# Node-phase sums of squares moved from the SBUF moment buffer to a PSUM tile, with the node logarithm split in two

A Trainium2 kernel in raw Bass, reviewed for correctness before it was run.

## The reference

~~~python
import numpy as np
import jax
import jax.numpy as jnp
def _softmax(x, axis=-1):
    return jax.nn.softmax(x, axis=axis)
def _gelu(x):
    return jax.nn.gelu(x, approximate=True)
def _silu(x):
    return jax.nn.silu(x)
def _sigmoid(x):
    return jax.nn.sigmoid(x)
def _layernorm(x, axis=-1, eps=1e-05):
    m = jnp.mean(x, axis=axis, keepdims=True)
    v = jnp.var(x, axis=axis, keepdims=True)
    return (x - m) / jnp.sqrt(v + eps)
def _scatter_add(tgt, idx, src, axis=0):
    return tgt.at[idx].add(src)
def _segment_sum(src, seg, n):
    return jax.ops.segment_sum(src, seg, n)
kernel_name = 'mk_gnn_preln_d1_gnn_r32_a22cc9'
def setup_inputs(seed: int=0):
    np.random.seed(seed)
    _w = jnp.asarray
    def _rec_inputs():
        import jax
        import jax.numpy as jnp
        _gk = jax.random.key(seed)
        x = -0.000202 + 1 * jax.random.normal(jax.random.fold_in(_gk, 1), (50000, 128), jnp.float32)
        src = jax.random.randint(jax.random.fold_in(_gk, 2), (25000,), 0, 50000, jnp.int32)
        dst = jnp.minimum((50000 * jax.random.uniform(jax.random.fold_in(_gk, 3), (25000,)) ** 2.0).astype(jnp.int32), 49999)
        _o = jnp.argsort(dst, stable=True)
        src = src[_o]
        dst = dst[_o]
        edge_weight = jax.random.uniform(jax.random.fold_in(_gk, 12), (25000,), jnp.float32, 0.0, 0.999998)
        return (x, src, dst, edge_weight)
    x, src, dst, edge_weight = _rec_inputs()
    def _L0_gnn_setup():
        import jax, jax.numpy as jnp
        import numpy as np
        N, E, H = (50000, 25000, 128)
        LN_EPS = 1e-05
        def layer_norm(x, gamma, beta):
            mu = jnp.mean(x, axis=-1, keepdims=True)
            var = jnp.mean((x - mu) ** 2, axis=-1, keepdims=True)
            return (x - mu) * jax.lax.rsqrt(var + LN_EPS) * gamma + beta
        key = jax.random.key(seed)
        ks = jax.random.split(key, 8)
        sc = 1.0 / np.sqrt(2 * H)
        return {'x': jax.random.normal(ks[0], (N, H), dtype=jnp.float32), 'edge_index': jax.random.randint(ks[1], (2, E), 0, N, dtype=jnp.int64), 'edge_weights': jax.random.uniform(ks[2], (E,), dtype=jnp.float32), 'msg_w': jax.random.normal(ks[3], (2 * H, H), dtype=jnp.float32) * sc, 'msg_b': jnp.zeros((H,), jnp.float32), 'msg_g': jnp.ones((H,), jnp.float32), 'msg_beta': jnp.zeros((H,), jnp.float32), 'upd_w': jax.random.normal(ks[4], (2 * H, H), dtype=jnp.float32) * sc, 'upd_b': jnp.zeros((H,), jnp.float32), 'upd_g': jnp.ones((H,), jnp.float32), 'upd_beta': jnp.zeros((H,), jnp.float32), 'gate_w': jax.random.normal(ks[5], (H, 1), dtype=jnp.float32) / np.sqrt(H), 'gate_b': jnp.zeros((1,), jnp.float32)}
    _L0_gnn_all = _L0_gnn_setup()
    _L0_gnn_in = {k: v for k, v in _L0_gnn_all.items() if k in ('msg_w', 'msg_b', 'msg_g', 'msg_beta', 'upd_w', 'upd_b', 'upd_g', 'upd_beta', 'gate_w', 'gate_b')}
    del _L0_gnn_all
    return {'x': x, 'src': src, 'dst': dst, 'edge_weight': edge_weight, 'L0_gnn_msg_w': _L0_gnn_in['msg_w'], 'L0_gnn_msg_b': _L0_gnn_in['msg_b'], 'L0_gnn_msg_g': _L0_gnn_in['msg_g'], 'L0_gnn_msg_beta': _L0_gnn_in['msg_beta'], 'L0_gnn_upd_w': _L0_gnn_in['upd_w'], 'L0_gnn_upd_b': _L0_gnn_in['upd_b'], 'L0_gnn_upd_g': _L0_gnn_in['upd_g'], 'L0_gnn_upd_beta': _L0_gnn_in['upd_beta'], 'L0_gnn_gate_w': _L0_gnn_in['gate_w'], 'L0_gnn_gate_b': _L0_gnn_in['gate_b']}
def reference(x, src, dst, edge_weight, L0_gnn_msg_w, L0_gnn_msg_b, L0_gnn_msg_g, L0_gnn_msg_beta, L0_gnn_upd_w, L0_gnn_upd_b, L0_gnn_upd_g, L0_gnn_upd_beta, L0_gnn_gate_w, L0_gnn_gate_b):
    import jax
    import jax.numpy as jnp
    def _L0_gnn_ref(x, edge_index, edge_weights, msg_w, msg_b, msg_g, msg_beta, upd_w, upd_b, upd_g, upd_beta, gate_w, gate_b):
        import jax, jax.numpy as jnp
        import numpy as np
        N, E, H = (50000, 25000, 128)
        LN_EPS = 1e-05
        def layer_norm(x, gamma, beta):
            mu = jnp.mean(x, axis=-1, keepdims=True)
            var = jnp.mean((x - mu) ** 2, axis=-1, keepdims=True)
            return (x - mu) * jax.lax.rsqrt(var + LN_EPS) * gamma + beta
        num_nodes = x.shape[0]
        src, dst = (edge_index[0], edge_index[1])
        em = jnp.concatenate([x[src], x[dst]], axis=-1)
        em = jax.nn.relu(layer_norm(em @ msg_w + msg_b, msg_g, msg_beta))
        em = em * edge_weights[:, None]
        msgs = jax.ops.segment_sum(em, dst, num_segments=num_nodes)
        counts = jax.ops.segment_sum(jnp.ones((src.shape[0], 1), x.dtype), dst, num_segments=num_nodes)
        valid = (counts > 0).astype(x.dtype)
        messages = msgs / (counts + 1e-08) * valid
        gate = jax.nn.sigmoid(x @ gate_w + gate_b)
        combined = jnp.concatenate([x, messages], axis=-1)
        h_new = jax.nn.relu(layer_norm(combined @ upd_w + upd_b, upd_g, upd_beta))
        return gate * h_new + (1.0 - gate) * x
    edge_index = jnp.stack([src, dst])
    h = jnp.maximum(_layernorm(x, axis=-1), 0.0)
    x = x + _L0_gnn_ref(h, edge_index, edge_weight, L0_gnn_msg_w, L0_gnn_msg_b, L0_gnn_msg_g, L0_gnn_msg_beta, L0_gnn_upd_w, L0_gnn_upd_b, L0_gnn_upd_g, L0_gnn_upd_beta, L0_gnn_gate_w, L0_gnn_gate_b)
    return x
_drawn_inputs = setup_inputs
def setup_inputs(seed=0):
    import zlib
    import numpy as np
    out = dict(_drawn_inputs(seed))
    spreads = {'L0_gnn_msg_b': (0.0, 0.659),
     'L0_gnn_msg_g': (1.0, 0.6),
     'L0_gnn_msg_beta': (0.0, 0.8),
     'L0_gnn_upd_b': (0.0, 0.1),
     'L0_gnn_upd_g': (1.0, 0.2),
     'L0_gnn_upd_beta': (0.0, 0.276)}
    factors = {}
    for name, (base, spread) in spreads.items():
        noise = np.random.default_rng([zlib.crc32(name.encode()), seed]).standard_normal(out[name].shape)
        drawn = base * np.exp(spread * noise) if base else spread * noise
        out[name] = jnp.asarray(drawn.astype(out[name].dtype))
    for name, factor in factors.items():
        out[name] = (out[name] * factor).astype(out[name].dtype)
    return out
~~~

## The kernel before

This version passed the check below.

Parts that the change does not touch are left out, as marked.

~~~python
from contextlib import ExitStack
import concourse.bass as bass
from concourse import mybir
N, E, H = 50000, 25000, 128
P = 128
G = 4
NG = -(-N // (P * G))
LAST_BASE = N - P * G
J = 196
EG = J // G
EPAD = P * J
FULL = E // J
REST = E - FULL * J
WIDE = 96
RING = 32
EARLY = 5
AHEAD = 7
REFILLED = 36
STAGED = 14
DIRECT = EG - STAGED
EPS = 1e-5
FAR = float(1 << 20)
TINY = 1e-30
NO_NODE = 1 << 17
EUN = 8
XS = 8
# ... lines 27 to 29 left out
ALU, ACT, AX = mybir.AluOpType, mybir.ActivationFunctionType, mybir.AxisListType
class Group:
# ... lines 32 to 35 left out
    def times(self, c, d=0):
        return c * self.at + d if self.turn is None else self.turn * (c * self.un) + (c * self.at + d)
    def rounds(self, c, d=0, ring=4):
        a = c * (self.at // ring) + d
        return a if self.turn is None else self.turn * (c * self.un // ring) + a
class Steps:
    def __init__(self, sem, per):
# ... lines 43 to 51 left out
    def after(self, eng, g, n=None):
        eng.wait_ge(self.sem, g.times(self.per, self.per if n is None else n))
def run_steps(eng, step, n_groups, skew, lead, un, first=0, beside=None, until=None):
    turns = ((n_groups - 1 if until is None else until) - lead) // un
    stop = lead + turns * un
    for s in range(first, lead):
# ... lines 58 to 75 left out
def build(nc, x, src, dst, edge_weight, msg_w, msg_b, msg_g, msg_beta, upd_w, upd_b, upd_g, upd_beta,
# ... lines 77 to 79 left out
    with ctx:
        def sb(name, shape, dt=f32):
            return ctx.enter_context(nc.sbuf_tensor(name, shape, dt))
        def sem(name):
            return ctx.enter_context(nc.semaphore(name))
        def sem4(name):
            return [sem(f"{name}{i}") for i in range(4)]
        sums_dram = nc.dram_tensor("running_sums", (EPAD, H), f32).ap()
        sorted_dram = nc.dram_tensor("sorted_edges", (EPAD, 4), i32).ap()
        staged_dram = nc.dram_tensor("staged_target_rows", (STAGED * P, G * H), f32).ap()
# ... lines 90 to 99 left out
        xload = sb("xload", [P, XS, G, H])
        junk = sb("junk", [P, 2, G, H], bf16)
        w_all = sb("w_all", [P, 4, H])
        w_u1 = sb("w_u1", [P, H + 1])
# ... lines 104 to 108 left out
        ones = hrow[:, 0, 0, :]
        below, above = (junk[:, 0, :, :].rearrange("p k h -> p (k h)").bitcast(f32)[:, i * H:(i + 1) * H] for i in range(2))
        bias = hrow[0:1, 1:3, :, :].rearrange("p a b h -> p (a b h)")[:, 0:3 * (2 * H + 1)].rearrange(
            "p (c h) -> p c h", c=3)
        bias_sum = sb("bias_sum", [1, 2])
# ... lines 114 to 119 left out
        st = sb("st", [P, 4, 2 * G, 6])
        mv = sb("mv", [P, 4, 16, 2])
        lnv = sb("lnv", [P, 4, 16])
        rs = sb("rs", [P, 4, 16])
        s_dif = sb("s_dif", [P, 2 * G])
# ... lines 125 to 143 left out
        flag_i = sb("flag_i", [1, 1], i32)
        eps_col = sb("eps_col", [P, 1])
        prep = acc[:, :, :, :].rearrange("p a b c -> p (a b c)")
        def pre(i, n=J):
# ... lines 148 to 158 left out
        TAIL_SLOT = EG - RING
# ... lines 160 to 168 left out
        pt = ctx.enter_context(nc.psum_tensor("pt", [P, 2, G * H], f32))
        pm = ctx.enter_context(nc.psum_tensor("pm", [P, G, H], f32))
        pa = ctx.enter_context(nc.psum_tensor("pa", [P, G * H], f32))
        py = ctx.enter_context(nc.psum_tensor("py", [P, 2, G, 2 * H], f32))
# ... lines 173 to 200 left out
        common = {
# ... lines 202 to 205 left out
            "gamma": 1, "beta": 1,
            "ln": 1, "rstd": 1,
            "h": 1,
            "ht": 1,
            "post": 1,
            "relu": 1,
            "final": 1,
            "flip": 1,
            "upd": 1,
        }
        nd = stages("node", common)
        tl = stages("tail", common)
        tl.update(stages("tail", {"msg": 1, "sum": 1, "aflip": 1, "at": 1}))
        ed = stages("edge", {**common, "stats": 4, "h": 2, "ht": 1, "flip": 2,
                             "gamma_m": 1,
                             "gate": 2,
                             "rest": 1,
                             "msgw": 1,
                             "sum": G,
                             "square_m": 1,
                             "at": 1,
                             "msg": 1,
                             "aflip": 1})
        def rows4(v):
            return v.rearrange("p (k h) -> p k h", h=H)
        def slot(g, part, n=G):
            a = (g.at % RING) * 2 * G * H + part * G * H
            return rows4(ring[:, a:a + n * H])
        def one_mark(L, eng, g, ins):
            L.begin(eng, g)
            L.mark(ins)
        def row_stats(L, g, rows, at):
            for m in range(rows.shape[1]):
                last = nc.vector.bn_stats(st[:, g.at % 4, at + m, :], rows[:, m, :])
            return last
        def aggregate(L, g, n):
            for m in range(n):
                last = nc.vector.bn_aggr(mv[:, (g.at + 1) % 4, m, :], st[:, g.at % 4, m, :])
            L.mark(last)
        def moment(L, g, n, which):
            s4 = (g.at + 1) % 4
            v = st[:, g.at % 4, 0:n, :]
            if which == 0:
                nc.vector.tensor_tensor(mv[:, s4, 0:n, 0], v[:, :, 1], v[:, :, 4], ALU.add)
                nc.vector.tensor_tensor(s_dif[:, 0:n], v[:, :, 1], v[:, :, 4], ALU.subtract)
                L.mark(nc.vector.tensor_tensor(s_var[:, 0:n], v[:, :, 2], v[:, :, 5], ALU.add))
            elif which == 1:
                L.mark(nc.vector.tensor_tensor(s_dif[:, 0:n], s_dif[:, 0:n], s_dif[:, 0:n], ALU.mult))
            else:
                L.mark(nc.vector.scalar_tensor_tensor(mv[:, s4, 0:n, 1], s_dif[:, 0:n], H / 4, s_var[:, 0:n],
                                                      ALU.mult, ALU.add))
        def logs(act, d, s, k, scale=1.0):
            one_mark(d["ln"], act, s, nc.scalar.activation(lnv[:, s.at % 4, 0:k], mv[:, s.at % 4, 0:k, 1], ACT.Ln,
                                                           bias=eps_col[:, :], scale=scale))
        def rstds(act, d, s, k):
            act.wait_ge(d["ln"].sem, s.times(1, 1))
            one_mark(d["rstd"], act, s, nc.scalar.activation(rs[:, s.at % 4, 0:k], lnv[:, s.at % 4, 0:k], ACT.Exp,
                                                             scale=-0.5))
        def minus_mean(dve, d, g, n, factor=-1.0):
            d["rstd"].after(dve, g.back(-1))
            s4 = (g.at + 1) % 4
            one_mark(d["nb"], dve, g, nc.vector.scalar_tensor_tensor(
                nb[:, s4, 0:n], mv[:, s4, 0:n, 0], factor, rs[:, s4, 0:n], ALU.mult, ALU.mult))
        def h_rows(g, dest, rows, at):
            s4 = (g.at + 1) % 4
            for m in range(rows.shape[1]):
                last = nc.scalar.activation(dest[:, m, :], rows[:, m, :], ACT.Relu, bias=nb[:, s4, at + m:at + m + 1],
                                            scale=rs[:, s4, at + m:at + m + 1])
            return last
        def squares(prod, slot, at, n=G, j=0, scale=float(H) ** -0.5):
            for k in range(n):
                last = nc.scalar.activation(junk[:, j, k, :], prod[:, k, 0:H], ACT.Square, scale=scale,
                                            accum_out=mv[:, slot, at + k, 1:2])
            return last
        def post(act, d, g, slot, at, n=G, scale=float(H) ** -0.5):
            d["upd"].after(act, g)
            squares(py[:, g.at % 2], slot, at, n, 0, scale)
            one_mark(d["post"], act, g, nc.scalar.activation(ge[:, g.at % 2, 0:n], py[:, g.at % 2, 0:n, H], ACT.Exp,
                                                             scale=-1.0))
        def gates(act, g, which):
            L, b = ed["gate"], g.at % 4
            if which == 0:
                ed["post"].after(act, g)
                L.begin(act, g)
                L.mark(nc.scalar.activation(e1[:, b, :], ge[:, g.at % 2, :], ACT.Ln, bias=1.0))
            else:
                L.wait()
                L.mark(nc.scalar.activation(gt[:, b, :], e1[:, b, :], ACT.Exp, scale=-1.0))
        def gated_relu(act, d, g, n=G, first=0, done=True):
            if first == 0:
                d["beta"].after(act, g)
            for k in range(first, n):
                last = nc.scalar.activation(t_buf[:, g.at % 4, k, :], t_buf[:, g.at % 4, k, :], ACT.Relu,
                                            scale=gt[:, g.at % 4, k:k + 1])
            if done:
                one_mark(d["relu"], act, g, last)
        def gain(dve, d, g, which, n=G):
            L, b = d["gain"], g.at % 4
            if which == 0:
                d["post"].after(dve, g)
                L.begin(dve, g)
                L.mark(nc.vector.tensor_scalar(e1[:, b, 0:n], ge[:, g.at % 2, 0:n], 1.0, None, ALU.add))
            elif which == 1:
                L.wait()
                L.mark(nc.vector.reciprocal(gt[:, b, 0:n], e1[:, b, 0:n]))
            else:
                L.wait()
                L.mark(nc.vector.tensor_scalar(omg[:, b, 0:n], gt[:, b, 0:n], -1.0, 1.0, ALU.mult, ALU.add))
        def mix_row(g, k, h, xr, dest):
            return nc.vector.scalar_tensor_tensor(dest[:, k, :], h[:, k, :], omg[:, g.at % 4, k:k + 1], xr[:, k, :],
                                                  ALU.mult, ALU.add)
        def over_rows(v, n=G):
            return v[:, :].unsqueeze(1).to_broadcast([P, n, H])
        def by_std(t, prod, slot, at, row, op=ALU.mult, n=G, before_last=None):
            for k in range(n):
                if k == n - 1 and before_last is not None:
                    before_last()
                last = nc.vector.scalar_tensor_tensor(t[:, k, :], prod[:, k, 0:H], rs[:, slot, at + k:at + k + 1],
                                                      row[:, :], ALU.mult, op)
            return last
        def beta(dve, d, g, t, by, n=G):
            d["gamma"].after(dve, g)
# ... lines 328 to 334 left out
        def _(sp):
# ... lines 336 to 342 left out
            def base(g):
                return LAST_BASE if g.turn is None and g.at == NG - 1 else g.times(P * G)
            def rows(t, g):
                b = base(g)
                v = t[b:b + P * G, :] if g.turn is None else t[bass.ds(b, P * G), :]
                return v.rearrange("(p k) h -> p k h", k=G)
            def node_step(s):
# ... lines 350 to 374 left out
            def edge_step(g):
                ed["sum"].after(sp, g)
                c = g.times(G)
                v = sums_v[:, c:c + G, :] if g.turn is None else sums_v[:, bass.ds(c, G), :]
                sp.dma_start(v, acc[:, g.at % 4]).then_inc(s_sums[g.at % 4], 16)
                i = g.at - 3 - (DIRECT - RING)
                if g.turn is None and 0 <= i < STAGED:
# ... lines 382 to 385 left out
                    if i >= 4:
                        sp.wait_ge(s_reload[i % 4], 16 * (i // 4))
                    sp.dma_start(slot(Group(q), 1), staged_dram[i * P:(i + 1) * P, :].rearrange("p (k h) -> p k h", k=G)
                                 ).then_inc(s_reload[i % 4], 16)
            run_steps(sp, edge_step, EG, 0, DIRECT - RING + 3 + STAGED, 4)
# ... lines 391 to 396 left out
        def _(pool):
            nc.gpsimd.memset(ones[:, :], 1.0)
            nc.gpsimd.memset(eps_col[:, :], EPS)
            nc.gpsimd.memset(ones3[:, :], 1.0)
            nc.gpsimd.iota(tidx[:, 2:3], [[0, 1]], base=0, channel_multiplier=J).then_inc(s_const, 1)
# ... lines 402 to 429 left out
            def gather(dest, rows, idx, s):
                pool.indirect_dma_start(out=dest, out_offset=None, in_=rows,
                                        in_offset=bass.IndirectOffsetOnAxis(ap=idx, axis=0),
                                        **(if_tail if rows is x else {})).then_inc(s, 16)
            def scatter(rows, idx, s):
                pool.indirect_dma_start(out=out, out_offset=bass.IndirectOffsetOnAxis(ap=idx, axis=0),
                                        in_=rows, in_offset=None, **if_tail).then_inc(s, 16)
            def gather_src(g, k):
                if k == 0 and g >= 4:
                    pool.wait_ge(s_gsrc[g % 4], G * 16 * (g // 4))
                c = g * G + k
                gather(slot(Group(g), 0)[:, k, :], x, src_i[:, c:c + 1], s_gsrc[g % 4])
            def gather_dst(g, k):
                if k == 0 and g >= 4:
                    pool.wait_ge(s_gdst[g % 4], G * 16 * (g // 4))
                c = g * G + k
                gather(slot(Group(g), 1)[:, k, :], x, gidx[:, c:c + 1], s_gdst[g % 4])
            pool.wait_ge(s_prep, BORDERS2)
            pool.wait_ge(s_e, 6 * 16)
# ... lines 449 to 452 left out
            prefetch = [(part, g, k) for g in range(RING)
                        for part in ((gather_dst,) if g < EARLY else (gather_src, gather_dst)) for k in range(G)]
            total, done, bounced = len(prefetch) + STAGED * G, 0, 0
            for g in range(NG):
# ... lines 457 to 473 left out
            refills = [(part, g, k) for g in range(RING, EG)
                       for part in (((gather_src,) if g >= RING + AHEAD else ()) + ((gather_dst,) if g < DIRECT else ()))
                       for k in range(G)]
            for i in range(4):
# ... lines 478 to 480 left out
            for g in range(EG):
# ... lines 482 to 491 left out
                for part, q, k in refills[refilled:upto]:
                    if k == 0 and part is gather_src:
                        ed["h"].after(pool, Group(q - RING), 1)
                    elif k == 0:
                        ed["mix"].after(pool, Group(q - RING))
                    assert q - RING <= g + (AHEAD if part is gather_src else 0)
                    part(q, k)
                refilled = upto
# ... lines 500 to 505 left out
        def _(dve):
# ... lines 507 to 514 left out
            nc.vector.memset(cont[:, :], 0.0)
            nc.vector.memset(mv[:, :, :, :], 1.0)
            link(nc.vector.memset(ones_j, 1.0))
            dve.wait_ge(s_dst, 3 * 16)
            dve.wait_ge(s_const, 2)
            def node_rows(s):
# ... lines 521 to 524 left out
                if new:
                    dve.wait_ge(s_x[s.at % XS], s.rounds(16, 16, XS))
                    L = nd["stats"]
# ... lines 528 to 539 left out
                if fin:
# ... lines 541 to 543 left out
                    one_mark(nd["gamma"], dve, g, by_std(t_buf[:, g.at % 4], py[:, g.at % 2], s.at % 4, G, g_upd, ALU.mult, G,
                                                         L.wait if new else None))
                elif new:
                    L.wait()
# ... lines 548 to 581 left out
            with dve.If(unordered > 0):
                fall = [0]
                def flink(ins, n=None):
                    fall[0] += 1
                    ins.then_inc(s_fall, 1)
                    dve.wait_ge(s_fall, fall[0] if n is None else n)
                nc.vector.memset(keys[:, E:EPAD], float(NO_NODE))
                nc.vector.memset(rec[:, :], 0)
# ... lines 590 to 593 left out
                with dve.Fori(0, J) as t:
                    d = dst_f[:, bass.ds(t, 1)]
                    for m in range(2):
                        nc.vector.tensor_scalar(smaller[:, m * half:(m + 1) * half], keys[:, m * half:(m + 1) * half], d, None,
                                                ALU.is_lt, ALU.add, accum_out=col[:, 4 + m:5 + m])
                    nc.vector.scalar_tensor_tensor(scr, key_cols[:, :, bass.ds(t, 1)].rearrange("p q a -> p (q a)"), d,
                                                   above[:, :], ALU.is_equal, ALU.mult,
                                                   accum_out=col[:, 6:7]).then_inc(s_fall, 1)
                    dve.wait_ge(s_fall, t * 3 + 2)
                    nc.vector.tensor_scalar(key_cols[:, :, bass.ds(t, 1)], key_cols[:, :, bass.ds(t, 1)], 0.5, None,
# ... lines 604 to 623 left out
            minus_mean(dve, nd, Group(0), G)
            nc.vector.tensor_scalar(gidx[:, :], dst_f, float(N - 1), None, ALU.min)
            link(nc.vector.tensor_tensor(cont[:, 1:J], dst_f[:, 1:J], dst_f[:, 0:J - 1], ALU.is_equal))
            assert prep_n[0] == TARGETS, prep_n
            nc.vector.tensor_tensor_scan(run_f, cont[:, 0:J], ones_j, 0.0, ALU.mult, ALU.add)
            dve.wait_ge(s_w, 11 * 16)
            nc.vector.tensor_scalar(sign[:, :], g_msg[:, :], 0.0, 2.0, ALU.is_ge, ALU.mult)
            nc.vector.reduce_sum(bias_sum[0:1, 0:2], bias[0:1, 0, 0:2 * H].rearrange("p (a h) -> p a h", a=2), AX.X)
            nc.vector.scalar_tensor_tensor(size_col[:, :], size_col[:, :], -1.0, size_col[:, :], ALU.mult, ALU.max)
            link(nc.vector.reduce_sum(wmean[:, :], w_all[:, :, :], AX.X))
# ... lines 634 to 636 left out
            link(nc.vector.tensor_scalar(wmean[:, :], wmean[:, :], 1.0 / H, None, ALU.mult))
            nc.vector.scalar_tensor_tensor(bias[0:1, 0, 0:H], bias[0:1, 0, 0:H], bias_sum[0:1, 0:1], sign[0:1, :],
                                           ALU.subtract, ALU.mult)
            link(nc.vector.tensor_scalar(bias[0:1, 0, H:2 * H], bias[0:1, 0, H:2 * H], bias_sum[0:1, 1:2], None,
                                         ALU.subtract))
            nc.vector.tensor_scalar(w_u1[:, 0:H], w_all[:, 2, :], wmean[:, 2:3], None, ALU.subtract)
            link(nc.vector.tensor_copy(bias_b[0:1, 0, :], bias[0:1, 0, :]))
            link(nc.vector.tensor_tensor(bias[0:1, 1, :], bias[0:1, 0, :], bias_b[0:1, 0, :], ALU.subtract))
            link(nc.vector.tensor_copy(bias_b[0:1, 1, :], bias[0:1, 1, :]))
            link(nc.vector.tensor_tensor(bias[0:1, 2, :], bias[0:1, 1, :], bias_b[0:1, 1, :], ALU.subtract))
            nc.vector.tensor_copy(bias_b[0:1, 2, :], bias[0:1, 2, :]).then_inc(s_bsplit, 1)
            dve.wait_ge(s_bsplit, 1)
            assert prep_n[0] == WEIGHTS, prep_n
# ... lines 650 to 677 left out
            def edge_step(s, node=None):
# ... lines 679 to 685 left out
                def mix_early(upto):
                    for k in range(early, upto):
                        mix_row(g, k, h_dst[:, (g.at + NG) % XS], slot(g, 1), o[:, g.at % 4])
                    return upto
                drained = fin and s.at >= EG
# ... lines 691 to 700 left out
                if new:
                    dve.wait_ge(s_gsrc[s.at % 4], s.rounds(G * 16, G * 16))
                    L = ed["stats"]
                    row_stats(L, s, slot(s, 0), 0)
                if live(s.back(1), EG):
                    minus_mean(dve, ed, s.back(1), 2 * G, -0.5)
                q = s.back(3)
                if live(q, EG):
# ... lines 709 to 711 left out
                    one_mark(ed["gamma_m"], dve, q, by_std(acc[:, q.at % 4], pm, s.at % 4, 2 * G, be_msg, ALU.add))
                if node is not None:
                    node_rows(node)
                if fin:
                    ed["rstd"].after(dve, s)
                    one_mark(ed["gamma"], dve, g, by_std(t_buf[:, g.at % 4], py[:, g.at % 2], s.at % 4, 3 * G, g_upd))
                    beta(dve, ed, g, t_buf[:, g.at % 4], be_upd)
                if new:
                    L.begin(dve, s)
                    if s.at >= DIRECT:
                        dve.wait_ge(s_reload[(s.at - DIRECT) % 4], 16 * ((s.at - DIRECT) // 4) + 16)
                    else:
                        dve.wait_ge(s_gdst[s.at % 4], s.rounds(G * 16, G * 16))
                    L.mark(row_stats(L, s, slot(s, 1), G))
                if live(q, EG):
                    weights = cont_wb[:, q.at * 2 * G + G:(q.at + 1) * 2 * G]
                    ed["gamma_m"].after(dve, q)
                    one_mark(ed["msgw"], dve, q, nc.vector.scalar_tensor_tensor(
                        acc[:, q.at % 4], acc[:, q.at % 4], 0.0, weights.unsqueeze(2).to_broadcast([P, G, H]),
                        ALU.max, ALU.mult))
                if node is not None:
                    node_sum(node)
                if fin and not drained:
                    ed["rest"].after(dve, g)
                    if beyond(g, 4):
                        dve.wait_ge(s_scat[g.at % 4], g.rounds(16 * G))
                    else:
                        dve.wait_ge(s_st[g.at], 16 * len(range(g.at, NG, 4)))
                if summing:
                    ed["msgw"].after(dve, m)
                    before = acc[:, (m.at - 1) % 4, G - 1, :]
                    S = ed["sum"]
                    S.begin(dve, m)
                for k in range(G):
# ... lines 746 to 751 left out
                    if fin and k >= early:
                        last = mix_row(g, k, h_dst[:, (g.at + NG) % XS], slot(g, 1), o[:, g.at % 4])
                    if new and k in (0, 2):
                        L.wait()
# ... lines 756 to 761 left out
                if s.turn is None and s.at == 0:
# ... lines 763 to 765 left out
                    link(nc.vector.scalar_tensor_tensor(cnt, is_last, col[:, 13:14], cnt, ALU.mult, ALU.add))
                    nc.vector.tensor_scalar(col[:, 16:17], col[:, 10:11], float(J), None, ALU.is_equal)
                    link(nc.vector.tensor_scalar(cnt, cnt, -1.0, None, ALU.add))
                elif s.turn is None and s.at == 1:
# ... lines 770 to 781 left out
                elif s.turn is None and s.at == 3:
# ... lines 783 to 785 left out
                    nc.vector.tensor_scalar(col[:, 20:21], col[:, 19:20], -FAR, FAR, ALU.mult, ALU.add)
                    link(nc.vector.scalar_tensor_tensor(ok, dst_f, float(N), ok, ALU.is_lt, ALU.mult))
                elif s.turn is None and s.at == 4:
                    link(nc.vector.tensor_scalar(ok, ok, -FAR, FAR, ALU.mult, ALU.add))
# ... lines 790 to 799 left out
            def tail_step(s):
                L = tl["stats"]
# ... lines 802 to 805 left out
                elif s.at == 2:
                    L.wait()
                    L.mark(nc.vector.bn_aggr(tail_mv[:, 0, :], tail_st[:, :]))
                elif s.at == 4:
                    tl["rstd"].after(dve, z)
                    one_mark(tl["nb"], dve, z, nc.vector.scalar_tensor_tensor(
                        tail_nb[:, :], tail_mv[:, 0, 0:1], -1.0, tail_rs[:, 0:1], ALU.mult, ALU.mult))
            straight_steps(edge_step, EG, 8, 6, tail_step)
            tl["msg"].after(dve, z)
            dve.wait_ge(s_tf, 16)
            one_mark(tl["sum"], dve, z, nc.vector.tensor_tensor(tail_a, pm[:, 0, :], tail_f, ALU.add))
            for k in range(3):
                gain(dve, tl, z, k, 1)
            tl["gain"].after(dve, z)
            one_mark(tl["mix"], dve, z, mix_row(z, 0, th, tx, tail_o.unsqueeze(1)))
            ed["final"].after(dve, Group(EG - 1))
            dve.wait_ge(tl["rstd"].sem, 2)
            one_mark(tl["gamma"], dve, z, nc.vector.scalar_tensor_tensor(
                t_buf[:, 0, 0, :], py[:, 0, 0, 0:H], tail_rs[:, 1:2], g_upd[:, :], ALU.mult, ALU.mult))
            beta(dve, tl, z, t_buf[:, 0, 0:1], be_upd, 1)
            final(dve, nc.vector, tl, z, tail_o.unsqueeze(1), 1)
        @block.scalar
        def _(act):
            act.dma_start(w_all[:, 0:2, :], msg_w.rearrange("(a p) h -> p a h", p=P)).then_inc(s_w, 16)
            act.dma_start(w_all[:, 2:4, :], upd_w.rearrange("(a p) h -> p a h", p=P)).then_inc(s_w, 16)
            act.dma_start(bias[0:1, 0, 0:H], msg_b.rearrange("(a h) -> a h", a=1)).then_inc(s_w, 16)
            act.dma_start(bias[0:1, 0, H:2 * H], upd_b.rearrange("(a h) -> a h", a=1)).then_inc(s_w, 16)
            act.dma_start(bias[0:1, 0, 2 * H:2 * H + 1], gate_b.rearrange("(a h) -> a h", a=1)).then_inc(s_w, 16)
            act.dma_start(w_u1[:, H:H + 1], gate_w).then_inc(s_w, 16)
            for dest, a in ((g_msg, msg_g), (be_msg, msg_beta), (g_upd, upd_g), (be_upd, upd_beta)):
                act.dma_start(dest[:, :], a.partition_broadcast(P)).then_inc(s_w, 16)
            act.dma_start(size_col[:, :], msg_g.rearrange("(h a) -> h a", a=1)).then_inc(s_w, 16)
            nc.scalar.preload_act_table_set("natural_log_exp_and_others")
            act.wait_ge(s_prep, BORDERS1)
            def evacuate(d, g, dest, source, func, stage, flip):
                d[flip].after(act, g)
                one_mark(d[stage], act, g, nc.scalar.activation(dest, source, func))
            def node_step(s):
                r = s.back(6)
                if live(r, NG):
                    gated_relu(act, nd, r, 1, done=False)
                if live(s.back(1), NG):
                    nd["stats"].after(act, s.back(1))
                if live(s.back(4), NG):
                    nd["post"].after(act, s.back(4))
                logs(act, nd, s, 2 * G)
                filling = not beyond(s, 4)
                if filling:
                    rstds(act, nd, s, 2 * G)
                g = s.back(2)
                if live(g, NG):
                    evacuate(nd, g, ht_dst[:, g.at % 4, :], pt[:, g.at % 2, :], ACT.Copy, "ht", "flip")
                if not filling:
                    rstds(act, nd, s, 2 * G)
                if live(r, NG):
                    gated_relu(act, nd, r, first=1)
                node_h(s)
                node_post(s)
            def node_h(s):
                g = s.back(1)
                if live(g, NG):
                    nd["nb"].after(act, g)
                    one_mark(nd["h"], act, g, h_rows(g, hrow[:, g.at % 4], xload[:, g.at % XS], 0))
            def node_post(s):
                if live(s.back(3), NG):
                    post(act, nd, s.back(3), (s.at + 1) % 4, G)
            def edge_step(s, node=None):
                if live(s.back(1), EG):
                    ed["stats"].after(act, s.back(1))
                if live(s.back(7), EG):
                    ed["post"].after(act, s.back(7))
                if live(s.back(3), EG):
                    ed["square_m"].after(act, s.back(3))
                logs(act, ed, s, 4 * G, 1.0 / H)
                rstds(act, ed, s, 4 * G)
                if node is not None and live(node.back(4), NG):
                    if live(node.back(1), NG):
                        nd["stats"].after(act, node.back(1))
                    nd["post"].after(act, node.back(4))
                    logs(act, nd, node, 2 * G)
                    rstds(act, nd, node, 2 * G)
                g = s.back(2)
                if live(g, EG):
                    ed["flip"].after(act, g, 1)
                    if g.turn is None and g.at == 0:
                        for b in range(2):
                            act.wait_ge(s_staged[b], 16 * STAGED // 2)
                    nc.scalar.activation(ht_src[:, g.at % 2, :], pt[:, 0, :], ACT.Copy)
                    ed["flip"].after(act, g)
                    one_mark(ed["ht"], act, g, nc.scalar.activation(ht_dst[:, (g.at + NG) % 4, :], pt[:, 1, :], ACT.Copy))
                if node is not None:
                    n = node.back(2)
                    if live(n, NG):
                        evacuate(nd, n, ht_dst[:, n.at % 4, :], pt[:, n.at % 2, :], ACT.Copy, "ht", "flip")
                    if live(node.back(6), NG):
                        gated_relu(act, nd, node.back(6))
                g = s.back(5)
                if live(g, EG):
                    evacuate(ed, g, at_[:, g.at % 2, :], pa[:, :], ACT.Copy, "at", "aflip")
                if live(s.back(6), EG):
                    post(act, ed, s.back(6), (s.at + 1) % 4, 3 * G, G, 1.0)
                g = s.back(1)
                if live(g, EG):
                    ed["nb"].after(act, g)
                    H_ = ed["h"]
                    H_.begin(act, g)
                    H_.mark(h_rows(g, hrow[:, (g.at + NG) % 4], slot(g, 0), 0))
                if node is not None:
                    node_h(node)
                if live(s.back(6), EG):
                    gates(act, s.back(6), 0)
                if live(g, EG):
                    H_.mark(h_rows(g, h_dst[:, (g.at + NG) % XS], slot(g, 1), G))
                if node is not None:
                    node_post(node)
                if live(s.back(6), EG):
                    gates(act, s.back(6), 1)
                if live(s.back(7), EG):
                    ed["gate"].after(act, s.back(7))
                    gated_relu(act, ed, s.back(7))
                if live(s.back(2), EG):
                    ed["msg"].after(act, s.back(2))
                    one_mark(ed["square_m"], act, s.back(2), squares(pm, (s.at + 1) % 4, 2 * G, G, 1, 1.0))
            run_steps(act, node_step, NG, 0, 9, 8)
            for s in range(6):
                edge_step(Group(s), Group(NG + s))
            z = Group(0)
            def tail_std(n):
                nc.scalar.activation(tail_ln[:, n:n + 1], tail_mv[:, n, 1:2], ACT.Ln, bias=eps_col[:, :]
                                     ).then_inc(tl["ln"].sem, 1)
                act.wait_ge(tl["ln"].sem, n + 1)
                nc.scalar.activation(tail_rs[:, n:n + 1], tail_ln[:, n:n + 1], ACT.Exp, scale=-0.5
                                     ).then_inc(tl["rstd"].sem, 1)
            def tail_step(s):
# ... lines 940 to 942 left out
                elif s.at == 5:
                    tl["nb"].after(act, z)
                    one_mark(tl["h"], act, z, nc.scalar.activation(tail_h, tail_x, ACT.Relu, bias=tail_nb[:, :],
                                                                   scale=tail_rs[:, 0:1]))
            straight_steps(edge_step, EG, 7, 6, tail_step)
            evacuate(tl, z, ht_dst[:, 0, 0:H], pt[:, 0, 0:H], ACT.Copy, "ht", "flip")
            evacuate(tl, z, at_[:, 1, 0:H], pa[:, 0:H], ACT.Copy, "at", "aflip")
            tl["upd"].after(act, z)
            nc.scalar.activation(junk[:, 0, 0, :], py[:, 0, 0, 0:H], ACT.Square, scale=float(H) ** -0.5,
                                 accum_out=tail_mv[:, 1, 1:2])
            one_mark(tl["post"], act, z, nc.scalar.activation(ge[:, 0, 0:1], py[:, 0, 0:1, H], ACT.Exp, scale=-1.0))
            tl["post"].after(act, z)
            tail_std(1)
            gated_relu(act, tl, z, 1)
        @block.tensor
        def _(pe):
# ... lines 959 to 976 left out
            def node_step(s):
# ... lines 978 to 982 left out
                if live(g, NG):
# ... lines 984 to 986 left out
                    for k in range(0, G, 2):
                        put_bias(py[:, g.at % 2, k:k + 2, 0:H + 1], H, 2 * H + 1)
                    for k in range(G):
                        last = nc.tensor.matmul(py[:, g.at % 2, k, 0:H + 1], ht_dst[:, g.at % 4, k * H:(k + 1) * H],
                                                w_u1[:, :], start=False, stop=k % 2 == 1)
                    one_mark(nd["upd"], pe, g, last)
            def edge_step(s):
                g = s.back(5)
                if live(g, EG):
                    ed["sum"].after(pe, g)
                    one_mark(ed["aflip"], pe, g, flip(pa[:, :], acc[:, g.at % 4]))
                g = s.back(2)
                if live(g, EG):
# ... lines 1000 to 1016 left out
                if live(g, EG):
                    if beyond(g, 2):
                        ed["gamma"].after(pe, g.back(2))
                    else:
                        nd["gamma"].after(pe, Group(NG - 1))
                    ed["at"].after(pe, g)
                    for k in range(0, G, 2):
                        put_bias(py[:, g.at % 2, k:k + 2, 0:H + 1], H, 2 * H + 1)
                    for k in range(G):
                        nc.tensor.matmul(py[:, g.at % 2, k, 0:H], at_[:, g.at % 2, k * H:(k + 1) * H], w_all[:, 3, :],
                                         start=False, stop=False)
                        last = nc.tensor.matmul(py[:, g.at % 2, k, 0:H + 1], ht_dst[:, (g.at + NG) % 4, k * H:(k + 1) * H],
                                                w_u1[:, :], start=False, stop=k % 2 == 1)
                    one_mark(ed["upd"], pe, g, last)
# ... lines 1031 to 1050 left out
            pe.wait_ge(tl["sum"].sem, 1)
            nc.tensor.transpose(pa[:, 0:H], tail_a, ident[:, :]).then_inc(tl["aflip"].sem, 1)
            tl["ht"].after(pe, z)
            tl["at"].after(pe, z)
            put_bias(py[:, 0, 0:1, 0:H + 1], H, 2 * H + 1)
            nc.tensor.matmul(py[:, 0, 0, 0:H], at_[:, 1, 0:H], w_all[:, 3, :], start=False, stop=False)
            nc.tensor.matmul(py[:, 0, 0, 0:H + 1], ht_dst[:, 0, 0:H], w_u1[:, :], start=False, stop=True
                             ).then_inc(tl["upd"].sem, 1)
INPUTS = ["x", "src", "dst", "edge_weight"] + ["L0_gnn_" + n for n in (
    "msg_w", "msg_b", "msg_g", "msg_beta", "upd_w", "upd_b", "upd_g", "upd_beta", "gate_w", "gate_b")]
def kernel(**inputs):
# ... lines 1062 to 1066 left out
    for name in INPUTS:
        a = np.ascontiguousarray(inputs[name])
        arrays[f"in_{name}"] = a
        args.append(nc.dram_tensor(f"in_{name}", a.shape, mybir.dt.from_np(a.dtype), kind="ExternalInput").ap())
    out = nc.dram_tensor("out", (N, H), f32, kind="ExternalOutput").ap()
# ... lines 1072 to 1075 left out
~~~

## The change

In the node phase the update product's sum of squares is accumulated into `pa`, a PSUM bank that only the edge and tail code shown uses, instead of into `mv`. ScalarE is close to PSUM, so the four small accumulator writes per group should cost less there. `logs_node` then takes the logarithm in two instructions, one over the row variances in `mv` and one over the sums in `pa`. Both fill the same `lnv` row, so `rstds` and everything after it stay as they were.

~~~diff
--- before.py
+++ after.py
@@ -253,8 +253,12 @@
                 L.mark(nc.vector.tensor_tensor(s_dif[:, 0:n], s_dif[:, 0:n], s_dif[:, 0:n], ALU.mult))
             else:
                 L.mark(nc.vector.scalar_tensor_tensor(mv[:, s4, 0:n, 1], s_dif[:, 0:n], H / 4, s_var[:, 0:n],
                                                       ALU.mult, ALU.add))
+        def logs_node(act, s):
+            nc.scalar.activation(lnv[:, s.at % 4, 0:G], mv[:, s.at % 4, 0:G, 1], ACT.Ln, bias=eps_col[:, :])
+            one_mark(nd["ln"], act, s, nc.scalar.activation(lnv[:, s.at % 4, G:2 * G], pa[:, s.at % 4 * G:s.at % 4 * G + G],
+                                                            ACT.Ln, bias=eps_col[:, :]))
         def logs(act, d, s, k, scale=1.0):
             one_mark(d["ln"], act, s, nc.scalar.activation(lnv[:, s.at % 4, 0:k], mv[:, s.at % 4, 0:k, 1], ACT.Ln,
                                                            bias=eps_col[:, :], scale=scale))
         def rstds(act, d, s, k):
@@ -276,11 +280,18 @@
             for k in range(n):
                 last = nc.scalar.activation(junk[:, j, k, :], prod[:, k, 0:H], ACT.Square, scale=scale,
                                             accum_out=mv[:, slot, at + k, 1:2])
             return last
+        def node_squares(prod, slot):
+            for k in range(G):
+                nc.scalar.activation(junk[:, 0, k, :], prod[:, k, 0:H], ACT.Square, scale=float(H) ** -0.5,
+                                     accum_out=pa[:, slot * G + k:slot * G + k + 1])
         def post(act, d, g, slot, at, n=G, scale=float(H) ** -0.5):
             d["upd"].after(act, g)
-            squares(py[:, g.at % 2], slot, at, n, 0, scale)
+            if d is nd:
+                node_squares(py[:, g.at % 2], slot)
+            else:
+                squares(py[:, g.at % 2], slot, at, n, 0, scale)
             one_mark(d["post"], act, g, nc.scalar.activation(ge[:, g.at % 2, 0:n], py[:, g.at % 2, 0:n, H], ACT.Exp,
                                                              scale=-1.0))
         def gates(act, g, which):
             L, b = ed["gate"], g.at % 4
@@ -847,9 +858,9 @@
                 if live(s.back(1), NG):
                     nd["stats"].after(act, s.back(1))
                 if live(s.back(4), NG):
                     nd["post"].after(act, s.back(4))
-                logs(act, nd, s, 2 * G)
+                logs_node(act, s)
                 filling = not beyond(s, 4)
                 if filling:
                     rstds(act, nd, s, 2 * G)
                 g = s.back(2)
@@ -881,9 +892,9 @@
                 if node is not None and live(node.back(4), NG):
                     if live(node.back(1), NG):
                         nd["stats"].after(act, node.back(1))
                     nd["post"].after(act, node.back(4))
-                    logs(act, nd, node, 2 * G)
+                    logs_node(act, node)
                     rstds(act, nd, node, 2 * G)
                 g = s.back(2)
                 if live(g, EG):
                     ed["flip"].after(act, g, 1)
~~~

## The check

The check is the build for the chip, then a run in the instruction-level simulator with its race detector on. The run must end, and the outputs must be finite and agree with the reference within bounds. The ways it can end:

A. it passes
B. a data race: two accesses to the same memory (SBUF, PSUM or DRAM) that nothing orders, a PSUM bank conflict among them
C. a semaphore race: a wait that different increments can meet, or an increment or clear that is not ordered with a wait and can change what the wait sees
D. deadlock or hang: instructions wait on each other for ever, whether the build finds the cycle, the simulator stops, or the run times out
E. NaN or inf turns up in an output or on the way
F. wrong values: finite, but they differ from the reference by more than the check allows
G. a read of memory that was never written or still holds another tile's data, or an access out of bounds
H. the build refuses the kernel: no space, an operand or instruction that the hardware rules do not allow, or a check of the builder such as low-precision accumulation
I. the chip stops the program with an error

## The review, before the run

**Start of the ring (least trust).** `post` for group s-3 runs in step s and writes slot `(s.at + 1) % 4` of `pa`. `logs_node` in step s reads slot `s.at % 4`.
- The first live `post` is in step 3 and fills slot 0, which step 4 reads.
- `node_step` calls `logs_node(act, s)` with no `live` guard, so steps 0, 1, 2 and 3 read `pa[:, 0:4]`, `[4:8]`, `[8:12]` and `[12:16]`. No `node_squares` has written any of them.

The old code had the same lag, but read from `mv`, which `nc.vector.memset(mv[:, :, :, :], 1.0)` fills and which ACT's `act.wait_ge(s_prep, BORDERS1)` appears to cover. The change adds no such fill for `pa`.

In the code shown, `pa` is otherwise written only by `flip(pa[:, :], acc[...])` in edge steps from 5 on and by the tail transpose. Both come long after node step 3. Never-written PSUM is NaN in the simulator. The second Ln of step 0 therefore reads unwritten bytes and puts NaN in `lnv[:, 0, G:2*G]`, and `rstds` carries it into `rs`.

Those lanes serve only groups that are not live, so the final output would not show it. The fault is the read and the NaN on the way. Only a preparation step in the omitted lines that fills all 16 columns on 128 partitions would save it. Small border matmuls would hardly do so.

**Preparation use of `pa`.** If hidden PE or DVE border work uses this bank after `BORDERS1`, early ACT reads would collide with it. The Trainium skill's "PSUM — Partial Sum Buffer" page counts two engines on one bank and quadrant as a collision even at different columns. Nothing shown proves such a use.

**Write then read of a live slot.** The accumulators of step s-1 are followed by the marked `ge` Exp. Step s waits with `nd["post"].after(act, s.back(4))`, which is that same group. This is the order the old version relied on. Safe.

**Reuse of a slot.** Step s reads slot s%4, and step s+3 writes it again. `rstds` waits for the `ln` mark on the second Ln, so the read has finished. The first Ln is earlier on the same engine. Safe.

**Hand-over to the edge phase.** The last node read of `pa` is at node NG+3, beside edge step 3. PE first flips into `pa` for edge group 0 after `ed["sum"].after(pe, g)`. DVE's node finishing work at NG+3 needs that step's `rstd`, which waits on `ln`. The edge sum comes later on DVE, so the read is ordered before the flip. The last accumulator write, beside edge step 2, is earlier still. Safe.

**Counts.** `ln` still gets one increment per step, since only the second Ln is marked. `post` still gets one. No wait changes its target.

**Edge and tail.** `post` with `ed` still takes `squares` into `mv`, and the tail has its own buffer. Edge step 0 reads `mv` 0:4G. Columns no longer written by nodes keep 1.0 from the memset. The `lnv` and `rs` layout is unchanged.

**Shapes and dtypes.** `pa` is `[P, 512]` f32 in one bank, and the four slots use columns 0 to 15. Accumulator columns are `[P, 1]` and the Ln input is `[P, 4]`, matching `lnv[:, s4, G:2*G]`. The same PSUM page allows fp32 ScalarE writes to PSUM. A builder restriction on an accumulator output in PSUM is a small remaining risk.

**Numerics.** Scale `H**-0.5` inside Square and `eps_col` inside Ln are the same as before, so live groups get the same values. Loop bodies advance by 8, so the modulo-4 slots hold across turns.

The unwritten read comes first, in node step 0. It may be reported as an uninitialised read or as the NaN it yields.

A 0.12, B 0.09, C 0.01, D 0.02, E 0.29, F 0.02, G 0.39, H 0.05, I 0.01

Forecast: G.

## The result

The version read memory that it had not written, or went out of bounds.

~~~text
RuntimeError: Attempt to read data for psum tensor pa (id: 3) accessed memory that's uninitialized
~~~

## The repair

A later version passed the same check. Against the failing version:

~~~diff
--- before.py
+++ after.py
@@ -249,21 +249,22 @@
                 nc.vector.tensor_tensor(mv[:, s4, 0:n, 0], v[:, :, 1], v[:, :, 4], ALU.add)
                 nc.vector.tensor_tensor(s_dif[:, 0:n], v[:, :, 1], v[:, :, 4], ALU.subtract)
                 L.mark(nc.vector.tensor_tensor(s_var[:, 0:n], v[:, :, 2], v[:, :, 5], ALU.add))
             elif which == 1:
                 L.mark(nc.vector.tensor_tensor(s_dif[:, 0:n], s_dif[:, 0:n], s_dif[:, 0:n], ALU.mult))
             else:
                 L.mark(nc.vector.scalar_tensor_tensor(mv[:, s4, 0:n, 1], s_dif[:, 0:n], H / 4, s_var[:, 0:n],
                                                       ALU.mult, ALU.add))
         def logs_node(act, s):
-            nc.scalar.activation(lnv[:, s.at % 4, 0:G], mv[:, s.at % 4, 0:G, 1], ACT.Ln, bias=eps_col[:, :])
-            one_mark(nd["ln"], act, s, nc.scalar.activation(lnv[:, s.at % 4, G:2 * G], pa[:, s.at % 4 * G:s.at % 4 * G + G],
-                                                            ACT.Ln, bias=eps_col[:, :]))
+            c = s.at % 4
+            nc.scalar.activation(lnv[:, c, 0:G], mv[:, c, 0:G, 1], ACT.Ln, bias=eps_col[:, :])
+            squares_of = pa[:, c * G:c * G + G] if live(s.back(4), NG) else mv[:, c, G:2 * G, 1]
+            one_mark(nd["ln"], act, s, nc.scalar.activation(lnv[:, c, G:2 * G], squares_of, ACT.Ln, bias=eps_col[:, :]))
         def logs(act, d, s, k, scale=1.0):
             one_mark(d["ln"], act, s, nc.scalar.activation(lnv[:, s.at % 4, 0:k], mv[:, s.at % 4, 0:k, 1], ACT.Ln,
                                                            bias=eps_col[:, :], scale=scale))
         def rstds(act, d, s, k):
             act.wait_ge(d["ln"].sem, s.times(1, 1))
             one_mark(d["rstd"], act, s, nc.scalar.activation(rs[:, s.at % 4, 0:k], lnv[:, s.at % 4, 0:k], ACT.Exp,
                                                              scale=-0.5))
         def minus_mean(dve, d, g, n, factor=-1.0):
             d["rstd"].after(dve, g.back(-1))
~~~

## Why

**The fault.** `logs_node` takes the second half of the logarithm from `pa[:, s.at % 4 * G:s.at % 4 * G + G]`. `node_step` calls it as `logs_node(act, s)`, with no `live` test, so it runs from the first step on. The only new writer of these columns is `node_squares`, reached through `node_post`, which is guarded by `live(s.back(3), NG)` and passes slot `(s.at + 1) % 4`.

**The count.** `run_steps(act, node_step, NG, 0, 9, 8)` starts at step 0. With G = 4 the reads and writes fall like this:

- Steps 0, 1, 2 and 3 read columns 0 to 3, 4 to 7, 8 to 11 and 12 to 15 of `pa`.
- The first `node_squares` runs in step 3 for group 0 and writes slot 0. It also stands after `logs_node` within the step.
- Slots 1, 2 and 3 are first written in steps 4, 5 and 6.
- From step 4 on, each read meets what the step before it wrote.

So the first four reads of `pa` have no producer. Among the lines shown, the other writers of `pa` are the edge `flip` and the tail transpose, which come after these steps. The simulator stopped with `Attempt to read data for psum tensor pa (id: 3) accessed memory that's uninitialized`. By the count, the first such read is the second Ln of step 0. The message names the tensor, not the step or the columns.

**Why the earlier version passed.** It had the same four warm-up reads, but they went to `mv`. `nc.vector.memset(mv[:, :, :, :], 1.0)` fills that buffer whole. Moving the sums to `pa` left that fill behind, and nothing took its place.

**The repair.** One line removes the fault:

`squares_of = pa[:, c * G:c * G + G] if live(s.back(4), NG) else mv[:, c, G:2 * G, 1]`

In steps 0 to 3, `s.back(4)` is no real group, so the Ln reads `mv`, which holds 1.0 from the memset. From step 4 on it reads `pa`, whose slot was filled in the step before for that same group. The condition matches the existing `nd["post"].after(act, s.back(4))`, so every read of `pa` now goes with a wait on its producer. The name `c` is only shorthand. The first Ln is unchanged, and so are the marks and the accumulator writes.

This is a cure, not a silencing: no read of unwritten bytes remains. The value read in those four steps is a filler, as it was in the passing version. The second Ln cannot simply be dropped there, because `rstds(act, nd, s, 2 * G)` reads all 2·G columns of `lnv`. Filling the 16 columns of `pa` beforehand would be another way, not run.

**What the other suspicions come to.** The repaired version passes with the accumulator output in PSUM and the edge phase's reuse of `pa` both unchanged. Neither was a fault of its own under this check.

**Not settled.** The lines where DVE selects the finishing group are left out. That no live group uses the `rs` columns G to 2·G of steps 0 to 3 is therefore inferred from the lag of four and from the filler values passing.

## On a chip

Probably only the checker objects: the PSUM page of the Trainium skill says that a fresh process reads zeros and that a later kernel finds what the previous one left, so the Ln would take zeros or stale numbers and might give NaN. As inferred above, those `lnv` and `rs` columns serve no live group and are overwritten from step 4 on, so the output should not change. No chip run is shown.

## The review in hindsight

The review named the cause and chose the right letter. The deciding step was to set the writer's slot and guard beside the reader's: "`node_step` calls `logs_node(act, s)` with no `live` guard", against a first live `post` in step 3. It then asked why the old version had survived the same lag, and found the memset of `mv` that has no counterpart for `pa`.

One flaw concerns the failure path. "The second Ln of step 0 therefore reads unwritten bytes and puts NaN in `lnv[:, 0, G:2*G]`" treats the read as going through, and the review gave E a chance of 0.29, though its last line allowed for both: "It may be reported as an uninitialised read or as the NaN it yields." The simulator refused the read itself, so the run stopped before that NaN could reach `lnv`.

Its findings on the hand-over to the edge phase and on slot reuse agree with the repaired version passing.

## What to carry to other kernels

When a value moves from one buffer to another, list what the old buffer received besides its main writer, above all a memset that covered the first trips of a pipeline. For each reader, compare its guard with its producer's guard and count the first trip on which each runs. A reader without a `live` test behind a producer that starts some steps later needs a filled buffer, another source for those steps, or a guard of its own together with its consumers. That nobody uses the result does not excuse the read in the simulator.
